# A change to a kernel

A Trainium2 kernel in Tile for eight cores. Each change is traced through the code before it is run; then its result is given, and at the end why.

## The inputs

From the reference program:

~~~python
kernel_name = 'mk_audio_tower_d2_tok_audfeat256_r4_e47ce2'
~~~

The reference program's inputs, by name, type and shape, before any split over the cores:

~~~text
x: bfloat16 [32, 512, 128]
L0_tok_kernel: bfloat16 [3, 128, 64]
L0_tok_bias: bfloat16 [64]
L0_tok_beta: bfloat16 [64]
L0_tok_moving_mean: bfloat16 [64]
L0_tok_moving_var: bfloat16 [64]
L0_attn_Q: bfloat16 [8, 32, 64]
L0_attn_K: bfloat16 [8, 32, 64]
L0_attn_VO: bfloat16 [8, 64, 64]
L0_ffn_W1: bfloat16 [64, 256]
L0_ffn_b1: bfloat16 [256]
L0_ffn_Wg: bfloat16 [256, 8]
L0_ffn_bg: bfloat16 [8]
L0_ffn_Wd: bfloat16 [8, 256, 64]
L0_ffn_bd: bfloat16 [8, 64]
L1_attn_Wq: bfloat16 [64, 64]
L1_attn_Wk: bfloat16 [64, 64]
L1_attn_Wv: bfloat16 [64, 64]
L1_attn_Wo: bfloat16 [64, 64]
L1_ffn_router_w1: bfloat16 [64, 32]
L1_ffn_router_b1: bfloat16 [32]
L1_ffn_router_w2: bfloat16 [32, 6]
L1_ffn_router_b2: bfloat16 [6]
L1_ffn_expert_w1: bfloat16 [6, 64, 64]
L1_ffn_expert_b1: bfloat16 [6, 64]
L1_ffn_expert_w2: bfloat16 [6, 64, 64]
L1_ffn_expert_b2: bfloat16 [6, 64]
L1_ffn_expert_w3: bfloat16 [6, 64, 64]
L1_ffn_expert_b3: bfloat16 [6, 64]
~~~

## The kernel

This version passes the check below.

~~~python
import contextlib
import concourse.bass as bass
import concourse.tile as tile
from concourse import mybir
F32 = mybir.dt.float32
F16 = mybir.dt.float16
BF = mybir.dt.bfloat16
OP = mybir.AluOpType
AF = mybir.ActivationFunctionType
AX = mybir.AxisListType
NB = 4
def input_shard_spec():
    return {"x": (("core_a", "core_b", "hbm"), None, None)}
def colblk(j):
    return (j % 2) * 2 + j // 2
class K:
    def __init__(self, tc, ins, outs, pools):
        self.tc, self.nc, self.out = tc, tc.nc, outs[0]
        self.ins = {n: v[tuple(slice(None) for _ in v.shape)] for n, v in ins.items()}
        self.cp, self.wp, self.pp, self.mA, self.mB, self.sp, self.vp = pools
        self.act = 0.0
        self.dve = 0.0
    def pick(self, n, half=False, bias=False):
        ca = n / 1.2 + (144 if bias else 51)
        cd = n / (1.92 if half else 0.96) + (130 if bias else 68)
        if self.act + ca < self.dve + cd:
            self.act += ca
            return True
        self.dve += cd
        return False
    def evict(self, out, in_, n, half=False):
        if self.pick(n, half):
            self.nc.scalar.copy(out=out, in_=in_)
        else:
            self.nc.vector.tensor_copy(out=out, in_=in_)
    def evict_relu(self, out, in_, n, bias):
        if self.pick(n, bias=True):
            self.nc.scalar.activation(out=out, in_=in_, func=AF.Relu, bias=bias)
        else:
            self.nc.vector.tensor_scalar(out=out, in0=in_, scalar1=bias, scalar2=0.0, op0=OP.add, op1=OP.max)
    def setup_a(self):
        nc, ins, cp, mA = self.nc, self.ins, self.cp, self.mA
        V, G, S, T = nc.vector, nc.gpsimd, nc.scalar, nc.tensor
        sy, ac = nc.sync, nc.scalar
        self.x_in = [cp.tile([128, 4, 128], BF, name=f"xin{b}") for b in range(NB)]
        kraw = cp.tile([128, 3, 64], BF, name="kraw")
        qk = cp.tile([128, 4, 64], BF, name="qkraw")
        bnr = cp.tile([128, 4, 64], BF, name="bnr")
        x = ins["x"]
        sy.dma_start(out=self.x_in[0][:], in_=x[0].rearrange("(p j) c -> p j c", j=4))
        ac.dma_start(out=kraw[:], in_=ins["L0_tok_kernel"].rearrange("k c o -> c k o"))
        for i, n in enumerate(("L0_attn_Q", "L0_attn_K")):
            (sy if i else ac).dma_start(out=qk[:, 2 * i:2 * i + 2, :], in_=ins[n].rearrange("(g h) r d -> (h r) g d", g=2))
        for i, n in enumerate(("L0_tok_bias", "L0_tok_moving_mean", "L0_tok_moving_var", "L0_tok_beta")):
            (sy if i % 2 else ac).dma_start(out=bnr[:, i, :], in_=ins[n].unsqueeze(0).to_broadcast([128, 64]))
        vo = cp.tile([128, 4, 64], BF, name="voraw")
        w1 = cp.tile([64, 256], BF, name="w1raw")
        wg = cp.tile([128, 2, 8], BF, name="wg")
        wd = cp.tile([128, 2, 8, 64], BF, name="wd")
        l1 = cp.tile([64, 4, 64], BF, name="l1raw")
        rw1 = cp.tile([64, 32], BF, name="rw1raw")
        ew1 = cp.tile([64, 6, 64], BF, name="ew1raw")
        rows = cp.tile([32, 128], BF, name="rows")
        bgr = cp.tile([128, 8], BF, name="bgr")
        bdp = cp.tile([128, 4, 64], BF, name="bdp")
        b3p = cp.tile([128, 4, 64], BF, name="b3p")
        G.memset(bdp[:], 0.0)
        G.memset(b3p[:], 0.0)
        w2 = cp.tile([128, 3, 128], BF, name="w2bd")
        w3 = cp.tile([128, 3, 128], BF, name="w3bd")
        rw2 = cp.tile([128, 8], BF, name="rw2p")
        idf = cp.tile([128, 128], F32, name="idf")
        G.memset(idf[:], 1.0)
        G.affine_select(out=idf[:], in_=idf[:], pattern=[[-1, 128]], compare_op=OP.is_equal, fill=0.0,
                        base=0, channel_multiplier=1)
        G.memset(w2[:], 0.0)
        G.memset(w3[:], 0.0)
        G.memset(rw2[:], 0.0)
        G.memset(rw2[32:33, :], -60000.0)
        G.memset(rows[:], 0.0)
        sy.dma_start(out=self.x_in[1][:], in_=x[1].rearrange("(p j) c -> p j c", j=4))
        sy.dma_start(out=vo[:], in_=ins["L0_attn_VO"].rearrange("(g h) d e -> (h d) g e", g=4))
        sy.dma_start(out=w1[:], in_=ins["L0_ffn_W1"])
        sy.dma_start(out=rows[0:2, :], in_=ins["L0_ffn_b1"].rearrange("(m p) -> m p", p=128))
        sy.dma_start(out=rows[2:5, :], in_=ins["L1_ffn_expert_b1"].rearrange("(g a) h -> g (a h)", a=2))
        sy.dma_start(out=rows[5:8, :], in_=ins["L1_ffn_expert_b2"].rearrange("(g a) h -> g (a h)", a=2))
        sy.dma_start(out=rows[8:9, 0:32], in_=ins["L1_ffn_router_b1"].unsqueeze(0))
        sy.dma_start(out=wg[:], in_=ins["L0_ffn_Wg"].rearrange("(m p) e -> p m e", p=128))
        sy.dma_start(out=bgr[:], in_=ins["L0_ffn_bg"].unsqueeze(0).to_broadcast([128, 8]))
        for j in range(4):
            sy.dma_start(out=bdp[32 * j:32 * j + 8, j, :], in_=ins["L0_ffn_bd"])
            sy.dma_start(out=b3p[32 * j:32 * j + 6, j, :], in_=ins["L1_ffn_expert_b3"])
        for m in range(2):
            sy.dma_start(out=wd[:, m], in_=ins["L0_ffn_Wd"][:, m * 128:(m + 1) * 128, :].rearrange("e p c -> p e c"))
        for i, n in enumerate(("Wq", "Wk", "Wv", "Wo")):
            sy.dma_start(out=l1[:, i, :], in_=ins["L1_attn_" + n])
        for b in range(2, NB):
            sy.dma_start(out=self.x_in[b][:], in_=x[b].rearrange("(p j) c -> p j c", j=4))
        sy.dma_start(out=rw1[:], in_=ins["L1_ffn_router_w1"])
        sy.dma_start(out=rw2[0:32, 0:6], in_=ins["L1_ffn_router_w2"])
        sy.dma_start(out=rw2[32:33, 0:6], in_=ins["L1_ffn_router_b2"].unsqueeze(0))
        sy.dma_start(out=ew1[:], in_=ins["L1_ffn_expert_w1"].rearrange("e d h -> d e h"))
        for a in range(2):
            sy.dma_start(out=w2[a * 64:(a + 1) * 64, :, a * 64:(a + 1) * 64],
                         in_=ins["L1_ffn_expert_w2"].rearrange("(g a) h f -> a h g f", a=2)[a])
            sy.dma_start(out=w3[a * 64:(a + 1) * 64, :, a * 64:(a + 1) * 64],
                         in_=ins["L1_ffn_expert_w3"].rearrange("(g a) h f -> a h g f", a=2)[a])
        idb = cp.tile([128, 128], BF, name="idb")
        idh = cp.tile([128, 128], F16, name="idh")
        V.tensor_copy(out=idb[:], in_=idf[:])
        V.tensor_copy(out=idh[:], in_=idf[:])
        cA = cp.tile([64, 128], BF, name="cA")
        cB = cp.tile([64, 128], BF, name="cB")
        V.memset(cA[:], 0.0)
        V.memset(cB[:], 0.0)
        V.tensor_scalar(out=cA[:, 0:64], in0=idf[0:64, 0:64], scalar1=-1.0 / 64, scalar2=None, op0=OP.add)
        V.tensor_copy(out=cB[:, 64:128], in_=cA[:, 0:64])
        self.mhalf = cp.tile([128, 4], F32, name="mhalf")
        G.memset(self.mhalf[:], -0.5)
        self.qpad = []
        for i in range(2):
            t_ = cp.tile([128, 8, 512], F16, name=f"qpad{i}")
            for g in range(2):
                (G if g else V).memset(t_[:, 4 * g:4 * g + 4, :], 0.0)
            self.qpad.append(t_)
        self.xh = []
        for i in range(2):
            t_ = cp.tile([128, 4, 66], F16, name=f"xh{i}")
            G.memset(t_[:, :, 64:66], 1.0)
            self.xh.append(t_)
        self.idf, self.idb, self.idh, self.cA, self.cB = idf, idb, idh, cA, cB
        kq = cp.tile([128, 3, 64], BF, name="kq")
        V.tensor_scalar(out=kq[:], in0=kraw[:], scalar1=0.0, scalar2=0.5, op0=OP.is_ge, op1=OP.subtract)
        self.kq = kq
        bnA = cp.tile([128, 64], F32, name="bnA")
        bnB = cp.tile([128, 64], F32, name="bnB")
        inv = cp.tile([128, 64], F32, name="bninv")
        V.tensor_scalar(out=inv[:], in0=bnr[:, 2, :], scalar1=1e-3, scalar2=None, op0=OP.add)
        S.activation(out=inv[:], in_=inv[:], func=AF.Sqrt)
        V.reciprocal(out=inv[:], in_=inv[:])
        V.tensor_scalar(out=bnA[:], in0=inv[:], scalar1=4.0, scalar2=None, op0=OP.mult)
        G.tensor_tensor(out=bnB[:], in0=bnr[:, 0, :], in1=bnr[:, 1, :], op=OP.subtract)
        G.tensor_tensor(out=bnB[:], in0=bnB[:], in1=inv[:], op=OP.mult)
        G.tensor_tensor(out=bnB[:], in0=bnB[:], in1=bnr[:, 3, :], op=OP.add)
        self.bnA, self.bnB = bnA, bnB
        self.off = dict(q=0, k=256, w1=512, rw1=768, ew1=896, g=1280, v=1408)
        wall = cp.tile([64, 1280], BF, name="wall")
        pt = mA.tile([64, 4, 128], BF, name="mA")
        for i in range(4):
            T.transpose(pt[:, i, :], qk[:, i, :], idb[:])
        V.tensor_copy(out=wall[:, 0:512], in_=pt[:].rearrange("p i c -> p (i c)"))
        self.wall = wall
        self.wA = cp.tile([128, 1472], F16, name="wA")
        self.wB = cp.tile([128, 1472], F16, name="wB")
        self.raw = (vo, w1, l1, rw1, ew1, rows)
        self.wg, self.wd, self.bgr, self.bdp, self.b3p = wg, wd, bgr, bdp, b3p
        self.w2, self.w3, self.rw2 = w2, w3, rw2
        for pool, wt, cm in ((self.mA, self.wA, cA), (self.mB, self.wB, cB)):
            pc = pool.tile([128, 512], F32, name="mA" if pool is self.mA else "mB")
            T.matmul(pc[:], lhsT=cm[:], rhs=wall[:, 0:512], start=True, stop=True)
            if pool is self.mA:
                V.tensor_copy(out=wt[:, 0:512], in_=pc[:])
            else:
                S.copy(out=wt[:, 0:512], in_=pc[:])
    def center(self, lo, hi, src):
        for wt, cm in ((self.wA, self.cA), (self.wB, self.cB)):
            pc = self.mB.tile([128, 512], F32, name="mB")
            self.nc.tensor.matmul(pc[:, 0:hi - lo], lhsT=cm[:], rhs=src, start=True, stop=True)
            self.evict(wt[:, lo:hi], pc[:, 0:hi - lo], hi - lo)
            yield
    def setup_b(self):
        nc, cp, mB = self.nc, self.cp, self.mB
        V, G, S, T = nc.vector, nc.gpsimd, nc.scalar, nc.tensor
        vo, w1, l1, rw1, ew1, rows = self.raw
        cA, cB, idf, idb, wall = self.cA, self.cB, self.idf, self.idb, self.wall
        self.Gp = [cp.tile([128, 4, 32], F16, name=f"Gp{i}") for i in range(2)]
        self.Gq = [cp.tile([128, 4, 32], F16, name=f"Gq{i}") for i in range(2)]
        for t_ in self.Gp + self.Gq:
            G.memset(t_[:], 0.0)
        cD = cp.tile([64, 128], BF, name="cD")
        cBD = cp.tile([128, 128], BF, name="cBD")
        G.memset(cBD[:], 0.0)
        G.tensor_copy(out=cD[:, 0:64], in_=cA[:, 0:64])
        G.tensor_copy(out=cD[:, 64:128], in_=cA[:, 0:64])
        G.tensor_copy(out=cBD[0:64, 0:64], in_=cA[:, 0:64])
        G.tensor_scalar(out=cBD[64:128, 64:128], in0=idf[64:128, 64:128], scalar1=-1.0 / 64, scalar2=None, op0=OP.add)
        yield
        vo16 = cp.tile([128, 4, 64], F16, name="vo16")
        pc = mB.tile([128, 512], F32, name="mB")
        T.matmul(pc[:, 0:256], lhsT=cBD[:], rhs=vo[:].rearrange("p g e -> p (g e)"), start=True, stop=True)
        self.evict(vo16[:].rearrange("p g e -> p (g e)"), pc[:, 0:256], 256)
        self.vo16 = vo16
        yield
        pb = mB.tile([128, 32], BF, name="mB")
        T.transpose(pb[:], rows[:], idb[0:32, 0:32])
        bcol = cp.tile([128, 9], F32, name="bcol")
        V.tensor_copy(out=bcol[:], in_=pb[:, 0:9])
        V.memset(bcol[32:33, 8:9], 1.0)
        self.bcol = bcol
        G.memset(wall[:, 768:896], 0.0)
        G.tensor_copy(out=wall[:, 512:768], in_=w1[:])
        G.tensor_copy(out=wall[:, 768:800], in_=rw1[:])
        G.tensor_copy(out=wall[:, 896:1280], in_=ew1[:].rearrange("p e h -> p (e h)"))
        yield
        yield from self.center(512, 768, wall[:, 512:768])
        r4i = cp.tile([128, 4], mybir.dt.int32, name="r4i")
        r4 = cp.tile([128, 4], F32, name="r4")
        G.iota(r4i[:], pattern=[[1, 4]], base=0, channel_multiplier=4)
        G.tensor_copy(out=r4[:], in_=r4i[:])
        G.tensor_scalar(out=r4[:], in0=r4[:], scalar1=1.0, scalar2=None, op0=OP.max)
        V.reciprocal(out=r4[:], in_=r4[:])
        rcp = mB.tile([128, 2, 256], F32, name="mB")
        rcr = cp.tile([128, 4, 128], F32, name="rcr")
        G.tensor_copy(out=rcr[:], in_=r4[:].unsqueeze(2).to_broadcast([128, 4, 128]))
        yield
        for j in range(4):
            T.matmul(rcp[:, j % 2, j // 2::2], lhsT=rcr[:, j, :], rhs=idf[:], start=True, stop=True)
        rc = cp.tile([128, 2, 256], F32, name="rc")
        self.evict(rc[:], rcp[:], 512)
        yield
        self.mask = []
        for hu in range(2):
            m0 = cp.tile([128, 2, 256], F32, name=f"mask{hu}0")
            G.affine_select(out=m0[:], in_=rc[:], pattern=[[1, 2], [2, 256]], compare_op=OP.is_ge, fill=0.0,
                            base=-hu, channel_multiplier=-2)
            m1 = cp.tile([128, 2, 128], F32, name=f"mask{hu}1")
            G.affine_select(out=m1[:], in_=rc[:, :, 128:256], pattern=[[1, 2], [2, 128]], compare_op=OP.is_ge, fill=0.0,
                            base=-hu, channel_multiplier=-2)
            self.mask.append((m0, m1))
            yield
        yield from self.center(768, 1280, wall[:, 768:1280])
        gt = cp.tile([64, 64], F16, name="gt")
        pg = mB.tile([64, 64], F32, name="mB")
        T.matmul(pg[:], lhsT=l1[:, 1, :], rhs=l1[:, 0, :], start=True, stop=True)
        self.evict(gt[:], pg[:], 64)
        yield
        wot = cp.tile([64, 64], BF, name="wot")
        pw = mB.tile([64, 64], BF, name="mB")
        T.transpose(pw[:], l1[:, 3, :], idb[0:64, 0:64])
        self.evict(wot[:], pw[:], 64)
        yield
        wh = cp.tile([64, 192], F16, name="wh")
        pg2 = mB.tile([64, 192], F32, name="mB")
        T.matmul(pg2[:, 0:128], lhsT=gt[:], rhs=cD[:], start=True, stop=True)
        T.matmul(pg2[:, 128:192], lhsT=l1[:, 2, :], rhs=wot[:], start=True, stop=True)
        self.evict(wh[:], pg2[:], 192)
        yield
        yield from self.center(1280, 1472, wh[:])
        vbd = cp.tile([128, 2, 64], F16, name="vbd")
        G.tensor_copy(out=vbd[:, 0, :], in_=self.wA[:, 1408:1472])
        G.tensor_copy(out=vbd[:, 1, :], in_=self.wB[:, 1408:1472])
        self.vbd = vbd
        self.A1 = []
        for i in range(2):
            row = []
            for hu in range(2):
                t_ = cp.tile([128, 2, 256], F16, name=f"A1_{i}{hu}")
                G.memset(t_[:, :, 0:128], 0.0)
                row.append(t_)
            self.A1.append(row)
        yield
    def ln(self, h, pool, tag, xh=None):
        nc, wp = self.nc, self.wp
        V, G, T = nc.vector, nc.gpsimd, nc.tensor
        st = wp.tile([128, 4, 6], F32, name="lnst" + tag)
        mv = wp.tile([128, 4, 2], F32, name="lnmv" + tag)
        for s in range(4):
            V.bn_stats(out=st[:, s, :], in_=h[:, s, :])
        for s in range(4):
            V.bn_aggr(out=mv[:, s, :], in_=st[:, s, :])
        self.dve += 840
        yield
        r = wp.tile([128, 4], F32, name="lnr" + tag)
        G.tensor_scalar(out=r[:], in0=mv[:, :, 1], scalar1=1e-5, scalar2=None, op0=OP.add)
        G.tensor_tensor(out=r[:], in0=r[:], in1=self.mhalf[:], op=OP.pow)
        xs = wp.tile([128, 4, 64], F16, name="xh2" + tag)
        G.tensor_tensor(out=xs[:], in0=h[:], in1=r[:].unsqueeze(2).to_broadcast([128, 4, 64]), op=OP.mult)
        if xh is not None:
            G.tensor_copy(out=xh[:, :, 0:64], in_=xs[:])
        yield
        px = self.pt([128, 2, 128], F16) if pool is None else pool.tile([128, 2, 128], F16, name="mA")
        for i in range(2):
            T.transpose(px[:, i, :], xs[:, 2 * i:2 * i + 2, :].rearrange("p a c -> p (a c)"), self.idh[:])
        return px
    def proj(self, out, w_lo, n, xT):
        T = self.nc.tensor
        T.matmul(out[:, 0:256], lhsT=self.wA[:, w_lo:w_lo + n], rhs=xT, start=True, stop=True)
        T.matmul(out[:, 256:512], lhsT=self.wB[:, w_lo:w_lo + n], rhs=xT, start=True, stop=True)
    def pre(self, b, st):
        nc, wp, mA = self.nc, self.wp, self.mA
        V, G, S, T = nc.vector, nc.gpsimd, nc.scalar, nc.tensor
        aT = wp.tile([128, 516], BF, name="aT")
        G.memset(aT[:, 512:516], 0.5)
        px = mA.tile([128, 4, 128], BF, name="mA")
        for j in range(4):
            T.transpose(px[:, j, :], self.x_in[b][:, j, :], self.idb[:])
        V.tensor_scalar(out=aT[:, 0:512].rearrange("c (p j) -> c j p", j=4), in0=px[:], scalar1=0.0, scalar2=0.5,
                        op0=OP.is_ge, op1=OP.subtract)
        self.dve += 600
        yield
        pc = mA.tile([128, 4, 64], F32, name="mA")
        for j in range(4):
            for k in range(3):
                T.matmul(pc[:, j, :], lhsT=aT[:, j + k:j + k + 509:4], rhs=self.kq[:, k, :], start=(k == 0), stop=(k == 2))
        h = wp.tile([128, 4, 64], F32, name="h0")
        V.tensor_tensor(out=h[:], in0=pc[:], in1=self.bnA[:].unsqueeze(1).to_broadcast([128, 4, 64]), op=OP.mult)
        G.tensor_tensor(out=h[:], in0=h[:], in1=self.bnB[:].unsqueeze(1).to_broadcast([128, 4, 64]), op=OP.add)
        self.dve += 335
        yield
        px = yield from self.ln(h, mA, "a", self.xh[b % 2])
        xT = wp.tile([128, 256], F16, name="xTa")
        self.evict(xT[:], px[:].rearrange("c i p -> c (i p)"), 256, True)
        yield
        qk = {}
        for g in (0, 2, 1, 3):
            pq = mA.tile([128, 512], F32, name="mA")
            self.proj(pq, g * 128, 128, xT[:])
            if g < 2 and b == 0:
                for hh in range(4):
                    r = 32 * hh
                    self.evict(self.qpad[0][r:r + 32, 4 * g + hh, :], pq[r:r + 32, :], 512)
            else:
                t_ = wp.tile([128, 512], F16, name=f"qk{g}")
                self.evict(t_[:], pq[:], 512)
                qk[g] = t_
                if g < 2:
                    for hh in range(4):
                        r = 32 * hh
                        nc.sync.dma_start(out=self.qpad[b % 2][r:r + 32, 4 * g + hh, :], in_=t_[r:r + 32, :])
            yield
        st.update(h=h, xh=self.xh[b % 2], qk=qk, qp=self.qpad[b % 2])
    def scores(self, st, pr, s, P):
        nc = self.nc
        g = pr // 2
        kT, qp = st["qk"][2 + g], st["qp"]
        c = colblk(s) * 128
        ps = self.sp.tile([128, 2, 512], F32, name="sc")
        for hh in range(2):
            nc.tensor.matmul(ps[:, hh, :], lhsT=kT[:, c:c + 128], rhs=qp[:, 2 * pr + hh, :], start=True, stop=True)
        nc.scalar.activation(out=P[:, s], in_=ps[:], func=AF.Exp, scale=0.125)
        self.act += 904
    def pair_end(self, st, pr, P):
        nc, wp = self.nc, self.wp
        V, G, S, T = nc.vector, nc.gpsimd, nc.scalar, nc.tensor
        xh = st["xh"]
        if pr == 0:
            st["cT"] = wp.tile([128, 4, 4, 128], F16, name="ctxT")
        cn = wp.tile([128, 4, 2, 64], F16, name="cn")
        for hh in range(2):
            pv = self.vp.tile([128, 4, 65], F32, name="pv")
            for j in range(4):
                c = colblk(j) * 128
                for s in range(4):
                    kk = 127 if s >= 2 else 128
                    T.matmul(pv[:, j, :], lhsT=P[0:kk, s, hh, c:c + 128], rhs=xh[0:kk, s, 0:65],
                             start=(s == 0), stop=(s == 3))
                if j == 1:
                    yield
            rs = wp.tile([128, 4], F32, name="rs")
            V.reciprocal(out=rs[:], in_=pv[:, :, 64])
            V.tensor_tensor(out=cn[:, :, hh, :], in0=pv[:, :, 0:64], in1=rs[:].unsqueeze(2).to_broadcast([128, 4, 64]),
                            op=OP.mult)
            self.dve += 335 + 100
            yield
        pt = self.mA.tile([128, 4, 128], F16, name="mA")
        for j in range(4):
            T.transpose(pt[:, j, :], cn[:, j].rearrange("p a c -> p (a c)"), self.idh[:])
        self.evict(st["cT"][:, pr], pt[:], 512, True)
    def attn_out(self, st):
        nc, wp = self.nc, self.wp
        po = self.mA.tile([128, 4, 64], F32, name="mA")
        for j in range(4):
            for pr in range(4):
                nc.tensor.matmul(po[:, j, :], lhsT=st["cT"][:, pr, j, :], rhs=self.vo16[:, pr, :],
                                 start=(pr == 0), stop=(pr == 3))
        h2 = wp.tile([128, 4, 64], F32, name="h1")
        nc.vector.tensor_tensor(out=h2[:], in0=po[:], in1=st["h"][:], op=OP.add)
        self.dve += 335
        st["h"] = h2
    def pt(self, shape, dt):
        return self.post_pool.tile(shape, dt, name=self.post_tag)
    def gateT(self, Gt):
        pg = self.pt([128, 128], F16)
        self.nc.tensor.transpose(pg[:], Gt[:].rearrange("p j e -> p (j e)"), self.idh[:])
        gT = self.wp.tile([128, 128], F16, name="gT")
        self.evict(gT[:], pg[:], 128, True)
        yield
        return gT
    def ffn0(self, b, st):
        nc, wp = self.nc, self.wp
        V, G, S, T = nc.vector, nc.gpsimd, nc.scalar, nc.tensor
        h = st["h"]
        px = yield from self.ln(h, None, "b")
        xT = wp.tile([128, 256], F16, name="xTb")
        self.evict(xT[:], px[:].rearrange("c i p -> c (i p)"), 256, True)
        yield
        H = wp.tile([128, 2, 512], F16, name="H")
        for m in range(2):
            pq = self.pt([128, 512], F32)
            self.proj(pq, self.off["w1"] + m * 128, 128, xT[:])
            S.activation(out=H[:, m, :], in_=pq[:], func=AF.Gelu, bias=self.bcol[:, m:m + 1])
            self.act += 571
            if m == 1:
                self.act += 2566
            yield
        pl = self.pt([128, 4, 8], F32)
        for j in range(4):
            c = colblk(j) * 128
            for m in range(2):
                T.matmul(pl[:, j, :], lhsT=H[:, m, c:c + 128], rhs=self.wg[:, m, :], start=(m == 0), stop=(m == 1))
        L = wp.tile([128, 4, 8], F32, name="L0")
        V.tensor_tensor(out=L[:], in0=pl[:], in1=self.bgr[:].unsqueeze(1).to_broadcast([128, 4, 8]), op=OP.add)
        mx = wp.tile([128, 4], F32, name="mx0")
        V.tensor_reduce(out=mx[:], in_=L[:], axis=AX.X, op=OP.max)
        V.tensor_tensor(out=L[:], in0=L[:], in1=mx[:].unsqueeze(2).to_broadcast([128, 4, 8]), op=OP.subtract)
        E = wp.tile([128, 4, 8], F32, name="E0")
        S.activation(out=E[:], in_=L[:], func=AF.Exp)
        self.act += 120
        yield
        Z = wp.tile([128, 4], F32, name="Z0")
        V.tensor_reduce(out=Z[:], in_=E[:], axis=AX.X, op=OP.add)
        V.reciprocal(out=Z[:], in_=Z[:])
        Gt = self.Gp[b % 2]
        Gm = wp.tile([128, 4, 8], F32, name="G0")
        G.tensor_scalar(out=Gm[:], in0=L[:], scalar1=0.0, scalar2=None, op0=OP.is_ge)
        G.tensor_tensor(out=Gt[:, :, 0:8], in0=Gm[:], in1=Z[:].unsqueeze(2).to_broadcast([128, 4, 8]), op=OP.mult)
        self.dve += 500
        yield
        gy = wp.tile([128, 4, 512], F16, name="gy")
        for j in range(4):
            c = colblk(j) * 128
            py = self.pt([128, 512], F32)
            for m in range(2):
                T.matmul(py[:], lhsT=H[:, m, c:c + 128], rhs=self.wd[:, m].rearrange("p e c -> p (e c)"),
                         start=(m == 0), stop=(m == 1))
            V.tensor_tensor(out=gy[:, j].rearrange("p (e c) -> p e c", c=64), in0=py[:].rearrange("p (e c) -> p e c", c=64),
                            in1=Gt[:, j, 0:8].unsqueeze(2).to_broadcast([128, 8, 64]), op=OP.mult)
            self.dve += 600
            yield
        gT = yield from self.gateT(Gt)
        po = self.pt([128, 4, 64], F32)
        T.matmul(po[:], lhsT=gT[:], rhs=self.bdp[:], start=True, stop=False, skip_group_check=True)
        for j in range(4):
            for e in range(8):
                T.matmul(po[:, j, :], lhsT=self.idh[:], rhs=gy[:, j, e * 64:(e + 1) * 64], start=False,
                         stop=(j == 3 and e == 7), skip_group_check=True)
        h2 = wp.tile([128, 4, 64], F32, name="h2")
        V.tensor_tensor(out=h2[:], in0=po[:], in1=h[:], op=OP.add)
        self.dve += 335
        st["h"] = h2
        yield
    def attn1(self, b, st):
        nc, wp = self.nc, self.wp
        V, G, S, T = nc.vector, nc.gpsimd, nc.scalar, nc.tensor
        h = st["h"]
        px = yield from self.ln(h, None, "b")
        xN = wp.tile([128, 256], F16, name="xN")
        self.evict(xN[:].rearrange("c (p i) -> c i p", i=2), px[:], 256, True)
        yield
        pq = self.pt([128, 512], F32)
        self.proj(pq, self.off["g"], 128, xN[:])
        qd = wp.tile([128, 512], F16, name="qd")
        self.evict(qd[:], pq[:], 512)
        yield
        pvv = self.pt([128, 2, 128], F32)
        for k in range(2):
            T.matmul(pvv[:, k, :], lhsT=xN[:, k * 128:(k + 1) * 128], rhs=self.vbd[:].rearrange("p a c -> p (a c)"),
                     start=True, stop=True)
        v = wp.tile([128, 2, 2, 64], F16, name="v1")
        self.evict(v[:].rearrange("p k a c -> p k (a c)"), pvv[:], 256)
        yield
        A0 = []
        A1 = self.A1[b % 2]
        for hu in range(2):
            r = hu * 64
            a0 = wp.tile([128, 2, 256], F16, name=f"A0_{hu}")
            pl = self.pt([128, 512], F32)
            T.matmul(pl[:], lhsT=xN[r:r + 64, 0:128], rhs=qd[r:r + 64, :], start=True, stop=True)
            V.scalar_tensor_tensor(out=a0[:].rearrange("p a b -> p (a b)"), in0=pl[:], scalar=0.0,
                                   in1=self.mask[hu][0][:].rearrange("p a b -> p (a b)"), op0=OP.max, op1=OP.mult)
            self.dve += 600
            A0.append(a0)
            yield
            pl2 = self.pt([128, 2, 128], F32)
            T.matmul(pl2[:], lhsT=xN[r:r + 64, 128:256], rhs=qd[r:r + 64, :].rearrange("c (a b) -> c a b", a=2)[:, :, 128:256],
                     start=True, stop=True)
            V.scalar_tensor_tensor(out=A1[hu][:, :, 128:256], in0=pl2[:], scalar=0.0,
                                   in1=self.mask[hu][1][:], op0=OP.max, op1=OP.mult)
            self.dve += 335
            yield
        po = self.pt([128, 4, 64], F32)
        for j in range(4):
            f, i = j % 2, j // 2
            n = 0
            for hu in range(2):
                for k in range(2):
                    A = A0[hu] if k == 0 else A1[hu]
                    T.matmul(po[:, j, :], lhsT=A[:, f, i::2], rhs=v[:, k, hu, :], start=(n == 0), stop=(n == 3))
                    n += 1
        h2 = wp.tile([128, 4, 64], F32, name="h3")
        V.tensor_tensor(out=h2[:], in0=po[:], in1=h[:], op=OP.add)
        self.dve += 335
        st["h"] = h2
        yield
    def ffn1(self, b, st, out):
        nc, wp = self.nc, self.wp
        V, G, S, T = nc.vector, nc.gpsimd, nc.scalar, nc.tensor
        h = st["h"]
        px = yield from self.ln(h, None, "b")
        xT = wp.tile([128, 256], F16, name="xTb")
        self.evict(xT[:], px[:].rearrange("c i p -> c (i p)"), 256, True)
        yield
        rh = wp.tile([128, 512], F16, name="rh")
        pq = self.pt([128, 512], F32)
        self.proj(pq, self.off["rw1"], 128, xT[:])
        self.evict_relu(rh[:], pq[:], 512, self.bcol[:, 8:9])
        yield
        pl = self.pt([128, 4, 8], F32)
        for j in range(4):
            c = colblk(j) * 128
            T.matmul(pl[:, j, :], lhsT=rh[:, c:c + 128], rhs=self.rw2[:], start=True, stop=True)
        m8 = wp.tile([128, 4, 8], F32, name="m8")
        for s in range(4):
            V.max(out=m8[:, s, :], in_=pl[:, s, :])
        D = wp.tile([128, 4, 8], F32, name="D1")
        V.tensor_tensor(out=D[:], in0=pl[:], in1=m8[:, :, 0:1].to_broadcast([128, 4, 8]), op=OP.subtract)
        self.dve += 400
        yield
        d2 = wp.tile([128, 4], F32, name="d2")
        G.tensor_tensor(out=d2[:], in0=m8[:, :, 1], in1=m8[:, :, 0], op=OP.subtract)
        E = wp.tile([128, 4, 8], F32, name="E1")
        S.activation(out=E[:], in_=D[:], func=AF.Exp)
        e2 = wp.tile([128, 4], F32, name="e2")
        S.activation(out=e2[:], in_=d2[:], func=AF.Exp)
        self.act += 220
        yield
        h1 = wp.tile([128, 3, 512], BF, name="h1x")
        h2 = wp.tile([128, 3, 512], BF, name="h2x")
        for g in range(3):
            pq = self.pt([128, 512], F32)
            self.proj(pq, self.off["ew1"] + g * 128, 128, xT[:])
            self.evict_relu(h1[:, g], pq[:], 512, self.bcol[:, 2 + g:3 + g])
            yield
        Z = wp.tile([128, 4], F32, name="Z1")
        V.tensor_reduce(out=Z[:], in_=E[:], axis=AX.X, op=OP.add)
        V.reciprocal(out=Z[:], in_=Z[:])
        dp = wp.tile([128, 4], F32, name="dp")
        G.tensor_scalar(out=dp[:], in0=e2[:], scalar1=-1.0, scalar2=1.0, op0=OP.mult, op1=OP.add)
        G.tensor_tensor(out=dp[:], in0=dp[:], in1=Z[:], op=OP.mult)
        wdt = wp.tile([128, 4], F32, name="wdt")
        S.activation(out=wdt[:], in_=dp[:], func=AF.Tanh, scale=0.5)
        self.dve += 200
        self.act += 100
        yield
        w2 = wp.tile([128, 4], F32, name="w2t")
        G.tensor_scalar(out=w2[:], in0=wdt[:], scalar1=-0.5, scalar2=0.5, op0=OP.mult, op1=OP.add)
        Ga = wp.tile([128, 4, 8], F32, name="Ga")
        Gb = wp.tile([128, 4, 8], F32, name="Gb")
        G.tensor_scalar(out=Ga[:], in0=D[:], scalar1=0.0, scalar2=None, op0=OP.is_ge)
        G.tensor_tensor(out=Ga[:], in0=Ga[:], in1=wdt[:].unsqueeze(2).to_broadcast([128, 4, 8]), op=OP.mult)
        V.tensor_tensor(out=Gb[:], in0=D[:], in1=d2[:].unsqueeze(2).to_broadcast([128, 4, 8]), op=OP.is_ge)
        G.tensor_tensor(out=Gb[:], in0=Gb[:], in1=w2[:].unsqueeze(2).to_broadcast([128, 4, 8]), op=OP.mult)
        G.tensor_tensor(out=self.Gq[b % 2][:, :, 0:8], in0=Ga[:], in1=Gb[:], op=OP.add)
        self.dve += 100
        yield
        for g in range(3):
            pq = self.pt([128, 512], F32)
            T.matmul(pq[:], lhsT=self.w2[:, g, :], rhs=h1[:, g, :], start=True, stop=True)
            self.evict_relu(h2[:, g], pq[:], 512, self.bcol[:, 5 + g:6 + g])
            yield
        gy = wp.tile([128, 4, 384], BF, name="gy2")
        for j in range(4):
            c = colblk(j) * 128
            py = self.pt([128, 384], F32)
            for g in range(3):
                T.matmul(py[:, g * 128:(g + 1) * 128], lhsT=h2[:, g, c:c + 128], rhs=self.w3[:, g, :],
                         start=True, stop=True)
            V.tensor_tensor(out=gy[:, j].rearrange("p (e c) -> p e c", c=64), in0=py[:].rearrange("p (e c) -> p e c", c=64),
                            in1=self.Gq[b % 2][:, j, 0:6].unsqueeze(2).to_broadcast([128, 6, 64]), op=OP.mult)
            self.dve += 465
            yield
        gT = yield from self.gateT(self.Gq[b % 2])
        po = self.pt([128, 4, 64], F32)
        T.matmul(po[:], lhsT=gT[:], rhs=self.b3p[:], start=True, stop=False, skip_group_check=True)
        for j in range(4):
            for e in range(6):
                T.matmul(po[:, j, :], lhsT=self.idb[:], rhs=gy[:, j, e * 64:(e + 1) * 64], start=False,
                         stop=(j == 3 and e == 5), skip_group_check=True)
        V.tensor_tensor(out=out, in0=po[:], in1=h[:], op=OP.add)
        self.dve += 335
        yield
    def post(self, b, st, mine, done):
        yield from self.ffn0(b, st)
        yield from self.attn1(b, st)
        yield from self.ffn1(b, st, mine[:])
        done(b)
def kernel(tc, ins, outs):
    nc = tc.nc
    with (
        tc.sbuf_pool(name="const", bufs=1) as cp,
        tc.sbuf_pool(name="work", bufs=2) as wp,
        tc.sbuf_pool(name="pbuf", bufs=3) as pp,
        tc.psum_pool(name="mAp", bufs=1) as mA,
        tc.psum_pool(name="mBp", bufs=2) as mB,
        contextlib.ExitStack() as es,
    ):
        every = [cp.tile([128, 8, 256], BF, name=f"every{b}") for b in range(NB)]
        mine = [cp.tile([128, 4, 64], BF, name=f"mine{b}") for b in range(NB)]
        with tc.collective(replica_groups=[list(range(8))], shared_outs=[e[:] for e in every], sems=NB) as cc:
            sp = es.enter_context(tc.psum_pool(name="scp", bufs=2))
            vp = es.enter_context(tc.psum_pool(name="pvp", bufs=1))
            k = K(tc, ins, outs, (cp, wp, pp, mA, mB, sp, vp))
            k.post_pool, k.post_tag = mB, "mB"
            out = outs[0][:, :, :].rearrange("(r b) t c -> b r t c", b=NB)
            def done(b):
                cc.remote_dma_broadcast_einops(every[b][:], mine[b][:].rearrange("p j c -> p (j c)"),
                                               remote_sem=cc.sems[b], repeat="R p f -> S p R f")
            def store(b):
                cc.wait_inc(cc.sems[b], 16, acquire=[every[b][:]])
                nc.sync.dma_start(out=out[b][:, 0:508, :].rearrange("r (p j) c -> p r (j c)", j=4), in_=every[b][0:127])
                nc.scalar.dma_start(out=out[b][:, 508:510, :].rearrange("r j c -> r (j c)").unsqueeze(0),
                                    in_=every[b][127:128, :, 0:128])
            def run(g, n=10 ** 9):
                for _ in range(n):
                    try:
                        next(g)
                    except StopIteration:
                        return False
                return True
            k.setup_a()
            st = [dict() for _ in range(NB)]
            run(k.pre(0, st[0]))
            side = [k.setup_b()]
            pend = None
            for b in range(NB):
                nxt = k.pre(b + 1, st[b + 1]) if b + 1 < NB else None
                for pr in range(4):
                    P = pp.tile([128, 4, 2, 512], BF, name="P")
                    for s in range(4):
                        k.scores(st[b], pr, s, P)
                        if pend is not None:
                            if not run(pend[0], 1):
                                if pend[1] is not None:
                                    pend[1]()
                                pend = None
                        if nxt is not None and (pr, s) >= (0, 3):
                            run(nxt, 1)
                        for _ in range(2):
                            while side and not run(side[0], 1):
                                side.pop(0)
                    if pend is not None:
                        run(pend[0])
                        if pend[1] is not None:
                            pend[1]()
                        pend = None
                    fin = None
                    if pr == 3:
                        def fin(b=b):
                            k.attn_out(st[b])
                            side.append(k.post(b, st[b], mine[b], done))
                    pend = (k.pair_end(st[b], pr, P), fin)
                if nxt is not None:
                    run(nxt)
            run(pend[0])
            pend[1]()
            k.act = k.dve = max(k.act, k.dve)
            es.close()
            with tc.psum_pool(name="late", bufs=5, reuse_waits="tile") as late:
                k.post_pool, k.post_tag = late, "lt"
                while side:
                    for g in list(side):
                        if not run(g, 1):
                            side.remove(g)
            for b in range(NB):
                store(b)
~~~

## The check

Each version is built for the chip and then run in the instruction-level simulator with its race detector on. The run must end, and the outputs must be finite and agree with the reference within bounds. A version can fail by a data race, a semaphore race, a deadlock, NaN or inf, wrong values, a read of memory that it has not written, or a refusal by the build. The simulator fills memory that was never written with NaN and refuses most reads of bytes that still belong to an earlier tile. Tile gives a tile its slot at its first write; tiles of one tag take their slots in the order in which the code first writes them, while other ready work may be reordered; a deadlock over slots is found when the kernel is built.

## Change 1, to the kernel above

~~~diff
--- before.py
+++ after.py
@@ -18,6 +18,7 @@
         self.tc, self.nc, self.out = tc, tc.nc, outs[0]
         self.ins = {n: v[tuple(slice(None) for _ in v.shape)] for n, v in ins.items()}
         self.cp, self.wp, self.pp, self.mA, self.mB, self.sp, self.vp = pools
+        self.phase = 1
         self.act = 0.0
         self.dve = 0.0
     def pick(self, n, half=False, bias=False):
@@ -173,8 +174,8 @@
         V, G, S, T = nc.vector, nc.gpsimd, nc.scalar, nc.tensor
         vo, w1, l1, rw1, ew1, rows = self.raw
         cA, cB, idf, idb, wall = self.cA, self.cB, self.idf, self.idb, self.wall
-        self.Gp = [cp.tile([128, 4, 32], F16, name=f"Gp{i}") for i in range(2)]
-        self.Gq = [cp.tile([128, 4, 32], F16, name=f"Gq{i}") for i in range(2)]
+        self.Gp = [cp.tile([128, 4, 32], F16, name=f"Gp{i}") for i in range(NB)]
+        self.Gq = [cp.tile([128, 4, 32], F16, name=f"Gq{i}") for i in range(NB)]
         for t_ in self.Gp + self.Gq:
             G.memset(t_[:], 0.0)
         cD = cp.tile([64, 128], BF, name="cD")
@@ -251,7 +252,7 @@
         G.tensor_copy(out=vbd[:, 1, :], in_=self.wB[:, 1408:1472])
         self.vbd = vbd
         self.A1 = []
-        for i in range(2):
+        for i in range(NB):
             row = []
             for hu in range(2):
                 t_ = cp.tile([128, 2, 256], F16, name=f"A1_{i}{hu}")
@@ -259,8 +260,9 @@
                 row.append(t_)
             self.A1.append(row)
         yield
-    def ln(self, h, pool, tag, xh=None):
-        nc, wp = self.nc, self.wp
+    def ln(self, h, pool, tag, xh=None, b=None):
+        nc = self.nc
+        wp = self.wp if b is None else self.wpb[b]
         V, G, T = nc.vector, nc.gpsimd, nc.tensor
         st = wp.tile([128, 4, 6], F32, name="lnst" + tag)
         mv = wp.tile([128, 4, 2], F32, name="lnmv" + tag)
@@ -277,7 +279,8 @@
         G.tensor_tensor(out=xs[:], in0=h[:], in1=r[:].unsqueeze(2).to_broadcast([128, 4, 64]), op=OP.mult)
         if xh is not None:
             G.tensor_copy(out=xh[:, :, 0:64], in_=xs[:])
-        yield
+        for _ in range(3):
+            yield
         px = self.pt([128, 2, 128], F16) if pool is None else pool.tile([128, 2, 128], F16, name="mA")
         for i in range(2):
             T.transpose(px[:, i, :], xs[:, 2 * i:2 * i + 2, :].rearrange("p a c -> p (a c)"), self.idh[:])
@@ -366,43 +369,46 @@
         for j in range(4):
             T.transpose(pt[:, j, :], cn[:, j].rearrange("p a c -> p (a c)"), self.idh[:])
         self.evict(st["cT"][:, pr], pt[:], 512, True)
-    def attn_out(self, st):
+    def attn_out(self, b, st):
         nc, wp = self.nc, self.wp
         po = self.mA.tile([128, 4, 64], F32, name="mA")
         for j in range(4):
             for pr in range(4):
                 nc.tensor.matmul(po[:, j, :], lhsT=st["cT"][:, pr, j, :], rhs=self.vo16[:, pr, :],
                                  start=(pr == 0), stop=(pr == 3))
-        h2 = wp.tile([128, 4, 64], F32, name="h1")
+        h2 = self.wpb[b].tile([128, 4, 64], F32, name="h1")
         nc.vector.tensor_tensor(out=h2[:], in0=po[:], in1=st["h"][:], op=OP.add)
         self.dve += 335
         st["h"] = h2
     def pt(self, shape, dt):
         return self.post_pool.tile(shape, dt, name=self.post_tag)
-    def gateT(self, Gt):
+    def gateT(self, b, Gt):
         pg = self.pt([128, 128], F16)
         self.nc.tensor.transpose(pg[:], Gt[:].rearrange("p j e -> p (j e)"), self.idh[:])
-        gT = self.wp.tile([128, 128], F16, name="gT")
+        gT = self.wpb[b].tile([128, 128], F16, name="gT")
         self.evict(gT[:], pg[:], 128, True)
         yield
         return gT
     def ffn0(self, b, st):
-        nc, wp = self.nc, self.wp
+        nc, wp = self.nc, self.wpb[b]
         V, G, S, T = nc.vector, nc.gpsimd, nc.scalar, nc.tensor
         h = st["h"]
-        px = yield from self.ln(h, None, "b")
+        px = yield from self.ln(h, None, "b", b=b)
         xT = wp.tile([128, 256], F16, name="xTb")
         self.evict(xT[:], px[:].rearrange("c i p -> c (i p)"), 256, True)
         yield
         H = wp.tile([128, 2, 512], F16, name="H")
+        if self.phase == 1:
+            pw = self.sp.tile([128, 2, 512], F32, name="sc")
+            pqs = [pw[:, 0, :], pw[:, 1, :]]
+        else:
+            pqs = [self.pt([128, 512], F32)[:], self.pt([128, 512], F32)[:]]
         for m in range(2):
-            pq = self.pt([128, 512], F32)
-            self.proj(pq, self.off["w1"] + m * 128, 128, xT[:])
-            S.activation(out=H[:, m, :], in_=pq[:], func=AF.Gelu, bias=self.bcol[:, m:m + 1])
-            self.act += 571
-            if m == 1:
-                self.act += 2566
-            yield
+            self.proj(pqs[m], self.off["w1"] + m * 128, 128, xT[:])
+        for m in range(2):
+            S.activation(out=H[:, m, :], in_=pqs[m], func=AF.Gelu, bias=self.bcol[:, m:m + 1])
+        self.act += 1142 + 2566
+        yield
         pl = self.pt([128, 4, 8], F32)
         for j in range(4):
             c = colblk(j) * 128
@@ -420,7 +426,7 @@
         Z = wp.tile([128, 4], F32, name="Z0")
         V.tensor_reduce(out=Z[:], in_=E[:], axis=AX.X, op=OP.add)
         V.reciprocal(out=Z[:], in_=Z[:])
-        Gt = self.Gp[b % 2]
+        Gt = self.Gp[b]
         Gm = wp.tile([128, 4, 8], F32, name="G0")
         G.tensor_scalar(out=Gm[:], in0=L[:], scalar1=0.0, scalar2=None, op0=OP.is_ge)
         G.tensor_tensor(out=Gt[:, :, 0:8], in0=Gm[:], in1=Z[:].unsqueeze(2).to_broadcast([128, 4, 8]), op=OP.mult)
@@ -437,7 +443,7 @@
                             in1=Gt[:, j, 0:8].unsqueeze(2).to_broadcast([128, 8, 64]), op=OP.mult)
             self.dve += 600
             yield
-        gT = yield from self.gateT(Gt)
+        gT = yield from self.gateT(b, Gt)
         po = self.pt([128, 4, 64], F32)
         T.matmul(po[:], lhsT=gT[:], rhs=self.bdp[:], start=True, stop=False, skip_group_check=True)
         for j in range(4):
@@ -450,10 +456,10 @@
         st["h"] = h2
         yield
     def attn1(self, b, st):
-        nc, wp = self.nc, self.wp
+        nc, wp = self.nc, self.wpb[b]
         V, G, S, T = nc.vector, nc.gpsimd, nc.scalar, nc.tensor
         h = st["h"]
-        px = yield from self.ln(h, None, "b")
+        px = yield from self.ln(h, None, "b", b=b)
         xN = wp.tile([128, 256], F16, name="xN")
         self.evict(xN[:].rearrange("c (p i) -> c i p", i=2), px[:], 256, True)
         yield
@@ -470,7 +476,7 @@
         self.evict(v[:].rearrange("p k a c -> p k (a c)"), pvv[:], 256)
         yield
         A0 = []
-        A1 = self.A1[b % 2]
+        A1 = self.A1[b]
         for hu in range(2):
             r = hu * 64
             a0 = wp.tile([128, 2, 256], F16, name=f"A0_{hu}")
@@ -503,10 +509,10 @@
         st["h"] = h2
         yield
     def ffn1(self, b, st, out):
-        nc, wp = self.nc, self.wp
+        nc, wp = self.nc, self.wpb[b]
         V, G, S, T = nc.vector, nc.gpsimd, nc.scalar, nc.tensor
         h = st["h"]
-        px = yield from self.ln(h, None, "b")
+        px = yield from self.ln(h, None, "b", b=b)
         xT = wp.tile([128, 256], F16, name="xTb")
         self.evict(xT[:], px[:].rearrange("c i p -> c (i p)"), 256, True)
         yield
@@ -560,7 +566,7 @@
         G.tensor_tensor(out=Ga[:], in0=Ga[:], in1=wdt[:].unsqueeze(2).to_broadcast([128, 4, 8]), op=OP.mult)
         V.tensor_tensor(out=Gb[:], in0=D[:], in1=d2[:].unsqueeze(2).to_broadcast([128, 4, 8]), op=OP.is_ge)
         G.tensor_tensor(out=Gb[:], in0=Gb[:], in1=w2[:].unsqueeze(2).to_broadcast([128, 4, 8]), op=OP.mult)
-        G.tensor_tensor(out=self.Gq[b % 2][:, :, 0:8], in0=Ga[:], in1=Gb[:], op=OP.add)
+        G.tensor_tensor(out=self.Gq[b][:, :, 0:8], in0=Ga[:], in1=Gb[:], op=OP.add)
         self.dve += 100
         yield
         for g in range(3):
@@ -576,10 +582,10 @@
                 T.matmul(py[:, g * 128:(g + 1) * 128], lhsT=h2[:, g, c:c + 128], rhs=self.w3[:, g, :],
                          start=True, stop=True)
             V.tensor_tensor(out=gy[:, j].rearrange("p (e c) -> p e c", c=64), in0=py[:].rearrange("p (e c) -> p e c", c=64),
-                            in1=self.Gq[b % 2][:, j, 0:6].unsqueeze(2).to_broadcast([128, 6, 64]), op=OP.mult)
+                            in1=self.Gq[b][:, j, 0:6].unsqueeze(2).to_broadcast([128, 6, 64]), op=OP.mult)
             self.dve += 465
             yield
-        gT = yield from self.gateT(self.Gq[b % 2])
+        gT = yield from self.gateT(b, self.Gq[b])
         po = self.pt([128, 4, 64], F32)
         T.matmul(po[:], lhsT=gT[:], rhs=self.b3p[:], start=True, stop=False, skip_group_check=True)
         for j in range(4):
@@ -601,16 +607,19 @@
         tc.sbuf_pool(name="work", bufs=2) as wp,
         tc.sbuf_pool(name="pbuf", bufs=3) as pp,
         tc.psum_pool(name="mAp", bufs=1) as mA,
-        tc.psum_pool(name="mBp", bufs=2) as mB,
+        tc.psum_pool(name="mBp", bufs=1) as mB,
+        contextlib.ExitStack() as es0,
         contextlib.ExitStack() as es,
     ):
         every = [cp.tile([128, 8, 256], BF, name=f"every{b}") for b in range(NB)]
         mine = [cp.tile([128, 4, 64], BF, name=f"mine{b}") for b in range(NB)]
         with tc.collective(replica_groups=[list(range(8))], shared_outs=[e[:] for e in every], sems=NB) as cc:
             sp = es.enter_context(tc.psum_pool(name="scp", bufs=2))
-            vp = es.enter_context(tc.psum_pool(name="pvp", bufs=1))
+            vp = es.enter_context(tc.psum_pool(name="pvp", bufs=2))
             k = K(tc, ins, outs, (cp, wp, pp, mA, mB, sp, vp))
             k.post_pool, k.post_tag = mB, "mB"
+            k.wpb = [es0.enter_context(tc.sbuf_pool(name=f"work{b}", bufs=1)) for b in range(3)]
+            k.wpb.append(k.wpb[0])
             out = outs[0][:, :, :].rearrange("(r b) t c -> b r t c", b=NB)
             def done(b):
                 cc.remote_dma_broadcast_einops(every[b][:], mine[b][:].rearrange("p j c -> p (j c)"),
@@ -627,45 +636,47 @@
                     except StopIteration:
                         return False
                 return True
-            k.setup_a()
-            st = [dict() for _ in range(NB)]
-            run(k.pre(0, st[0]))
-            side = [k.setup_b()]
-            pend = None
-            for b in range(NB):
-                nxt = k.pre(b + 1, st[b + 1]) if b + 1 < NB else None
-                for pr in range(4):
-                    P = pp.tile([128, 4, 2, 512], BF, name="P")
-                    for s in range(4):
-                        k.scores(st[b], pr, s, P)
-                        if pend is not None:
-                            if not run(pend[0], 1):
-                                if pend[1] is not None:
-                                    pend[1]()
-                                pend = None
-                        if nxt is not None and (pr, s) >= (0, 3):
-                            run(nxt, 1)
-                        for _ in range(2):
+            eng = {mybir.EngineType.PE, mybir.EngineType.DVE, mybir.EngineType.Activation, mybir.EngineType.Pool}
+            with tc.manual_schedule(engines=eng):
+                k.setup_a()
+                st = [dict() for _ in range(NB)]
+                run(k.pre(0, st[0]))
+                side = [k.setup_b()]
+                pend = None
+                for b in range(NB):
+                    nxt = k.pre(b + 1, st[b + 1]) if b + 1 < NB else None
+                    for pr in range(4):
+                        P = pp.tile([128, 4, 2, 512], BF, name="P")
+                        for s in range(4):
+                            k.scores(st[b], pr, s, P)
+                            if pend is not None:
+                                if not run(pend[0], 1):
+                                    if pend[1] is not None:
+                                        pend[1]()
+                                    pend = None
+                            if nxt is not None and pr >= 1:
+                                run(nxt, 1)
                             while side and not run(side[0], 1):
                                 side.pop(0)
-                    if pend is not None:
-                        run(pend[0])
-                        if pend[1] is not None:
-                            pend[1]()
-                        pend = None
-                    fin = None
-                    if pr == 3:
-                        def fin(b=b):
-                            k.attn_out(st[b])
-                            side.append(k.post(b, st[b], mine[b], done))
-                    pend = (k.pair_end(st[b], pr, P), fin)
-                if nxt is not None:
-                    run(nxt)
-            run(pend[0])
-            pend[1]()
+                        if pend is not None:
+                            run(pend[0])
+                            if pend[1] is not None:
+                                pend[1]()
+                            pend = None
+                        fin = None
+                        if pr == 3:
+                            def fin(b=b):
+                                k.attn_out(b, st[b])
+                                side.append(k.post(b, st[b], mine[b], done))
+                        pend = (k.pair_end(st[b], pr, P), fin)
+                    if nxt is not None:
+                        run(nxt)
+                run(pend[0])
+                pend[1]()
             k.act = k.dve = max(k.act, k.dve)
             es.close()
-            with tc.psum_pool(name="late", bufs=5, reuse_waits="tile") as late:
+            k.phase = 2
+            with tc.psum_pool(name="late", bufs=6, reuse_waits="tile") as late, tc.manual_schedule(engines=eng):
                 k.post_pool, k.post_tag = late, "lt"
                 while side:
                     for g in list(side):
~~~

### Trace

1. The diff in order.
   - `self.phase = 1` is added.
   - `Gp`, `Gq` and `A1` go from 2 copies to NB = 4.
   - `ln` takes `b` and picks `self.wpb[b]`; its second yield becomes three.
   - `attn_out`, `gateT`, `ffn0`, `attn1` and `ffn1` take tiles from `wpb[b]` and index `Gp[b]`, `Gq[b]`, `A1[b]`.
   - `ffn0` projects both halves first, into an "sc" tile in phase 1 or two `pt` tiles in phase 2.
   - `mB` goes from 2 to 1 buffer and `vp` from 1 to 2.
   - `es0` holds three one-buffer SBUF pools, with `wpb[3]` equal to `wpb[0]`.
   - The main loop and late loop are put under `manual_schedule` for PE, DVE, Activation and Pool.
   - `pre` advances only from `pr >= 1`; `side` advances one step per slot.
   - `late` has 6 buffers and phase becomes 2.

2. PSUM banks. Main phase: `mA` 1, `mB` 1, "sc" 2 x 4096 B = 4 banks, and "pv" at 4*65*4 = 1040 B, one bank each, 2. The sum is 8. After `es.close()`: 1 + 1 + 6 = 8. Both fit exactly.

3. SBUF space, per partition, is near the limit, so it is added in bytes.
   - const: inputs `xin`, `kraw`, `qkraw`, `bnr` 5504; `every` and `mine` 18432; `voraw` to `bgr` 4720; `bdp`, `b3p`, `w2bd`, `w3bd`, `rw2p` 2576; identities, `cA`, `cB`, `mhalf` 1552; `qpad`, `xh` 17440; `kq` and bn tiles 1152; `wall`, `wA`, `wB` 8448; `Gp`, `Gq` 2048; `cD`, `cBD`, `vo16`, `bcol`, `r4i`, `r4` 1092; `rcr`, `rc` 4096; masks 6144; `gt`, `wot`, `wh`, `vbd` 896; `A1` 8192. Total 82292.
   - pbuf: 3 x 8192 = 24576.
   - work: `aT` 1032, `h0` 1024, ln tiles 656, `xTa` 512, `qk` 4096, `ctxT` 4096, `cn` 1024, `rs` 16 = 12456, twice 24912.
   - each wpb: 26128, of which `gy` 4096, `h1x`, `h2x`, `gy2` 9216, `H` and `A0` 4096. Three give 78384.
   - Sum 210164. Rounding small tiles up to 32 B adds about 684, giving 210848. The Trainium skill puts the usable space on trn2 near 208 KiB, which is 212992. About 2.1 KB remains: it fits, narrowly.

4. Does a one-buffer pool meet two live tiles of one tag? Pools 1 and 2 each serve one batch. Pool 0 serves batches 0 and 3, so the position of `post(0)` when batch 3 starts matters. Yields per post: `ffn0` 4+1+1+1+1+4+1+1 = 14; `attn1` 4+1+1+1+4+1 = 12; `ffn1` 4+1+1+1+1+3+1+1+3+4+1+1 = 22; total 48.

5. `setup_b` has 17 yields and takes one per slot, so it ends at the 18th slot, `b=1, pr=0, s=1`. `pair_end` yields 4 times; the trailing `run(pend[0])` finishes it and calls `fin`, so `post(0)` joins `side` after `b=1, pr=0`. From slot 20 to 63 it gets 44 steps. It stops after `gy2` for j=0 and 1.

6. `attn_out(3)` writes "h1" in pool 0. Its previous holder was read last by the `h2` addition at the end of `ffn0(0)`, step 14, well before. Late rounds go post 0, 1, 2, 3. Round 1: post 0 does j=2 while post 3 writes `lnstb`, `lnmvb`. Round 2: j=3 against `lnrb`, `xh2b`. Round 3: `gT` against a bare yield. Round 4: the final addition reading `h3`, against a bare yield. Round 5: post 0 ends and calls `done(0)`; then post 3 writes `xTb`. Each overlapped tag has its old last read earlier in program order. So the shared pool forms no slot cycle.

7. Can `mB` with one slot wedge in strict order? In `setup_b`, `rcp` is named before a yield but first written after it, and only `side[0]` draws from `mB`. Every other tile, such as `pb`, `pg`, `pw`, `pg2`, is written and evicted in one step. The same holds in `post`: `px` leaves `ln` and is evicted before the next yield, and `pg` is copied before `gateT` yields. The slot always frees before its successor is written.

8. The borrowed "sc" tile: only `post(0)` reaches that line, at its sixth step, inside the main loop with phase 1 and `sp` open. Posts 1 to 3 start after `es.close()` with phase 2. `pw[:, 0, :]` and `pw[:, 1, :]` are one bank each, and each `proj` writes columns 0:256 and 256:512 of it. Both Gelu reads close the tile before the next yield. No PSUM tile of `post(0)` crosses the change of pool, since step 44 ended with its `py` read.

9. Delayed `pre`: 11 yields against 12 slots at `pr >= 1`, and `run(nxt)` finishes it before `scores` of the next batch. Slot pressure: `h0` for b+2 takes the buffer of `h0` for b, last read in `attn_out(b)` at the end of (b+1, pr 0), before `pre(b+2)` starts. `xh[b%2]` is rewritten from pr 1 on, after `pair_end(b, 3)` ended. `qk2` and `qk3` alternate over two buffers, with their older readers finished.

10. Engine order as a deadlock source: under a fixed program order every producer stands before its consumer in the text, and steps 4 to 9 show, for the slots they examine, the last reader ahead of the next first write. The sync queue, absent from `eng`, carries loads and `qpad` copies whose sources are earlier in the text. The order closes as one serial list.

11. First reads. `Gp[b]`, `Gq[b]` columns 8:32 are read by `gateT`; the `G.memset` loop runs over all eight tiles. `A1[i]` columns 0:128 are memset for four `i`, and 128:256 are written by `attn1` before the matmul. `wpb` is set before `setup_a`. `vo16` exists from `setup_b` step 2, before any `attn_out`. No unwritten byte appears.

12. `done(b)` now runs inside a manual block, with `mine[b]` written just before and one semaphore per batch; `store` stays outside it. Which engine issues the broadcast is not in the printed lines.

13. Weighed: no fault is met. The tightest item is SBUF at about 2.1 KB of headroom; the riskiest new access is batch 3 reusing pool 0 beside `post(0)`, closed by the three yields in `ln`, which hold `xTb` back until post 0 has ended, and by the old tags being read out. The forecast is a pass, with residual doubt on space and the manual block's handling of the collective.

Verdict before the run: it passes the check (chance of passing: 77 in 100).

### Result

The version passed the check.

## Why change 1 passed

A near version deadlocked:

~~~text
concourse.bass_interp.DeadlockException: Deadlock detected!
Tile h1_1996 (needed by I-1997, InstTensorTensor from kernel.py::379) is waiting for a slot of tag 'h1' (without tag= or offset=, a tile's tag is its name) of pool 'work' (bufs=2); all of that tag's slots are held by h1_1246, h1_1668.
If the tiles on a line above must be live at the same time, raise bufs= for their tag or give some of them another tag.
Core 0, ins I-2033, InstBNStats from kernel.py::269 deadlocked waiting for instruction I-1997, InstTensorTensor from kernel.py::379 to complete in instruction I-2033
[cut]
~~~

From that version to this one (the hunks that bear on the fault; 11 others are left out):

~~~diff
--- before.py
+++ after.py
@@ -369,5 +370,5 @@
             T.transpose(pt[:, j, :], cn[:, j].rearrange("p a c -> p (a c)"), self.idh[:])
         self.evict(st["cT"][:, pr], pt[:], 512, True)
-    def attn_out(self, st):
+    def attn_out(self, b, st):
         nc, wp = self.nc, self.wp
         po = self.mA.tile([128, 4, 64], F32, name="mA")
@@ -376,5 +377,5 @@
                 nc.tensor.matmul(po[:, j, :], lhsT=st["cT"][:, pr, j, :], rhs=self.vo16[:, pr, :],
                                  start=(pr == 0), stop=(pr == 3))
-        h2 = wp.tile([128, 4, 64], F32, name="h1")
+        h2 = self.wpb[b].tile([128, 4, 64], F32, name="h1")
         nc.vector.tensor_tensor(out=h2[:], in0=po[:], in1=st["h"][:], op=OP.add)
         self.dve += 335
@@ -582,8 +583,8 @@
                          start=True, stop=True)
             V.tensor_tensor(out=gy[:, j].rearrange("p (e c) -> p e c", c=64), in0=py[:].rearrange("p (e c) -> p e c", c=64),
-                            in1=self.Gq[b % 2][:, j, 0:6].unsqueeze(2).to_broadcast([128, 6, 64]), op=OP.mult)
+                            in1=self.Gq[b][:, j, 0:6].unsqueeze(2).to_broadcast([128, 6, 64]), op=OP.mult)
             self.dve += 465
             yield
-        gT = yield from self.gateT(self.Gq[b % 2])
+        gT = yield from self.gateT(b, self.Gq[b])
         po = self.pt([128, 4, 64], F32)
         T.matmul(po[:], lhsT=gT[:], rhs=self.b3p[:], start=True, stop=False, skip_group_check=True)
@@ -608,4 +609,5 @@
         tc.psum_pool(name="mAp", bufs=1) as mA,
         tc.psum_pool(name="mBp", bufs=1) as mB,
+        contextlib.ExitStack() as es0,
         contextlib.ExitStack() as es,
     ):
@@ -617,4 +619,6 @@
             k = K(tc, ins, outs, (cp, wp, pp, mA, mB, sp, vp))
             k.post_pool, k.post_tag = mB, "mB"
+            k.wpb = [es0.enter_context(tc.sbuf_pool(name=f"work{b}", bufs=1)) for b in range(3)]
+            k.wpb.append(k.wpb[0])
             out = outs[0][:, :, :].rearrange("(r b) t c -> b r t c", b=NB)
             def done(b):
~~~

The message names the tag "h1". A post holds its `h1` until the residual add that closes `ffn0`. Only `side[0]` advances, one step per slot, so `post(0)` takes all 44 remaining slots and posts 1 and 2 have not begun when `attn_out(3)` writes its tile. Three `h1` tiles, for batches 1, 2 and 3, must then live together.

The near version drew them all from pool 'work' with `bufs=2`. The message names `h1_1996` waiting while `h1_1246` and `h1_1668` hold every slot; likely these are batches 3, 1 and 2. Under `manual_schedule` the adds that would free them stand on DVE behind post 3's `bn_stats`, which waits for `attn_out(3)`, so the wait never ends. The code and the message give this rule: a slot's last reader must not stand, in an engine's fixed order, behind the next first write or behind work that waits for it.

`self.wpb[b].tile(...)` gives batches 1 and 2 their own pools. Batch 3 shares `wpb[0]` with batch 0, whose `h1` was last read at step 14 of 48.

The kernel before the change also used `wp` for "h1". There two steps per slot ended `post(0)` early and carried `post(1)` beyond `ffn0` before `attn_out(3)`.

On a chip. No chip run of this version is shown, and a pass in the simulator leaves that open.

The trace in hindsight. The forecast was right. Steps 4 to 6 decided it: 17 yields of `setup_b`, 48 of a post, 44 steps for `post(0)` in the main loop, and batch 0's "h1" dead before `attn_out(3)` writes. All recount correctly, as do the late rounds and the 210164 bytes in step 3. Step 13 credits the three yields with more than was needed: `post(0)` last read its `xTb` at step 37, in the `h1x` projections, so that tag was free in any case. The trace did not say why batches 1 and 2 need pools of their own; the near run shows that. Step 12 left open which engine issues the broadcast. The pass settles the doubts over space and the manual block's collective for the build and simulator only.

To carry over. When engines are put in a fixed program order and a stage is slowed, count for each tag how many tiles are live at each first write, and check that the old holder's last reader stands earlier in the text.
